# A change to a kernel

A Trainium2 kernel in Tile for eight cores. Each change is traced through the code before it is run; then its result is given, and at the end why.

## The inputs

From the reference program:

~~~python
kernel_name = 'mk_xattn_ffn_d1_seqx_r2_80f759'
_drawn_inputs = setup_float32
def setup_float32(seed: int=0):
    np.random.seed(seed)
    _w = jnp.asarray
    def _rec_inputs():
        import jax
        import jax.numpy as jnp
        _rk = jax.random.key(0)
        x = -0.000125 + 0.9999 * jax.random.normal(jax.random.fold_in(_rk, 1), (8, 100, 512), jnp.float32)
        _lenS = 100 - jax.random.randint(jax.random.fold_in(_rk, 7), (8,), 0, max(1, 100 // 4) + 1, jnp.int32)
        _lenS2 = 722 - jax.random.randint(jax.random.fold_in(_rk, 8), (8,), 0, max(1, 722 // 4) + 1, jnp.int32)
        _ctx_1024P = jax.random.normal(jax.random.fold_in(_rk, 11), (8, 16, 512), jnp.float32)
        _ctx_1024c = jax.random.dirichlet(jax.random.fold_in(_rk, 511), 0.3 * jnp.ones((16,), jnp.float32), (8, 722))
        _ctx_1024t = jnp.einsum('bsk,bkd->bsd', _ctx_1024c, _ctx_1024P)
        _ctx_1024t = _ctx_1024t * jax.lax.rsqrt(jnp.mean(jnp.square(_ctx_1024t)) + 1e-12) * 0.953939
        ctx_1024 = -1.78809e-06 + 0.0312453 * (_ctx_1024t + 0.3 * jax.random.normal(jax.random.fold_in(_rk, 611), (8, 722, 512), jnp.float32))
        return (x, ctx_1024)
    x, ctx_1024 = _rec_inputs()
    def _L0_xattn_setup():
        import jax, jax.numpy as jnp
        import numpy as np
        E, T, H, F = (16, 1024, 512, 2048)
        key = jax.random.key(0)
        kx, k1, k2, k3 = jax.random.split(key, 4)
        s = 1.0 / np.sqrt(H)
        return {'x': jax.random.normal(kx, (E, T, H), dtype=jnp.float32), 'w1': jax.random.normal(k1, (E, F, H), dtype=jnp.float32) * s, 'v1': jax.random.normal(k2, (E, F, H), dtype=jnp.float32) * s, 'w2': jax.random.normal(k3, (E, F, H), dtype=jnp.float32) * s}
    _L0_xattn_all = _L0_xattn_setup()
    _L0_xattn_in = {k: v for k, v in _L0_xattn_all.items() if k in ()}
    del _L0_xattn_all
    def _L0_ffn_setup():
        import jax, jax.numpy as jnp
        import numpy as np
        B, S, D, F, E = (2, 1024, 512, 1024, 16)
        key = jax.random.key(0)
        k = jax.random.split(key, 4)
        scale1 = float(np.sqrt(2.0 / D))
        scale2 = float(np.sqrt(2.0 / F))
        return {'h': jax.random.normal(k[0], (B, S, D), dtype=jnp.float32), 'router_w': jax.random.normal(k[1], (D, E), dtype=jnp.float32) * (1.0 / np.sqrt(D)), 'w1': jax.random.normal(k[2], (E, D, F), dtype=jnp.float32) * scale1, 'b1': jnp.zeros((E, F), dtype=jnp.float32), 'w2': jax.random.normal(k[3], (E, F, D), dtype=jnp.float32) * scale2, 'b2': jnp.zeros((E, D), dtype=jnp.float32)}
    _L0_ffn_all = _L0_ffn_setup()
    _L0_ffn_in = {k: v for k, v in _L0_ffn_all.items() if k in ('router_w', 'w1', 'b1', 'w2', 'b2')}
    del _L0_ffn_all
    return {'x': x, 'ctx_1024': ctx_1024, 'L0_ffn_router_w': _L0_ffn_in['router_w'], 'L0_ffn_w1': _L0_ffn_in['w1'], 'L0_ffn_b1': _L0_ffn_in['b1'], 'L0_ffn_w2': _L0_ffn_in['w2'], 'L0_ffn_b2': _L0_ffn_in['b2']}
def setup_float32(seed=0):
    import zlib
    import numpy as np
    out = dict(_drawn_inputs(seed))
    spreads = {'L0_ffn_b1': (0.0, 0.416), 'L0_ffn_b2': (0.0, 0.407)}
    factors = {}
    for name, (base, spread) in spreads.items():
        noise = np.random.default_rng([zlib.crc32(name.encode()), seed]).standard_normal(out[name].shape)
        drawn = base * np.exp(spread * noise) if base else spread * noise
        out[name] = jnp.asarray(drawn.astype(out[name].dtype))
    for name, factor in factors.items():
        out[name] = (out[name] * factor).astype(out[name].dtype)
    return out
def setup_inputs():
    return {k: jnp.asarray(v).astype(jnp.bfloat16) for k, v in setup_float32(0).items()}
~~~

## The kernel

This version passes the check below.

~~~python
import concourse.bass as bass
from concourse import mybir
from concourse.expressions import smax, smin
from concourse.replica_groups import get_cc_xor_peer_info
BF = mybir.dt.bfloat16
F32 = mybir.dt.float32
U32 = mybir.dt.uint32
I32 = mybir.dt.int32
ACT = mybir.ActivationFunctionType
ALU = mybir.AluOpType
AX = mybir.AxisListType
ET = mybir.EngineType
G = [list(range(8))]
MESH = ("core_a", "core_b", "hbm")
T, D, S, E, F = 100, 512, 722, 16, 1024
NB = 8
CAP = 256
W = CAP - 2
ROUND = 128
MORE = -(-(NB * T - W) // ROUND)
XW = T + E + 1
def input_shard_spec():
    return {
        "x": (MESH, None, None),
        "ctx_1024": (MESH, None, None),
        "L0_ffn_w1": (MESH, None, None),
        "L0_ffn_b1": (MESH, None),
        "L0_ffn_w2": (MESH, None, None),
    }
def kernel(tc, ins, outs):
    nc = tc.nc
    x, ctx = ins["x"], ins["ctx_1024"]
    rw, w1, b1 = ins["L0_ffn_router_w"], ins["L0_ffn_w1"], ins["L0_ffn_b1"]
    w2, b2 = ins["L0_ffn_w2"], ins["L0_ffn_b2"]
    out = outs[0]
    SB = [min(128, S - 128 * j) for j in range(6)]
    PE, AC, DV = ET.PE, ET.Activation, ET.DVE
    with tc.sbuf_pool(name="sb", bufs=1) as pool, tc.psum_pool(name="ps", bufs=1) as psp, \
            tc.manual_schedule(engines={PE, AC, DV, ET.Pool}):
        def sb(shape, dt, name):
            return pool.tile(shape, dt, name=name)
        def ps(shape, dt, name, bank):
            return psp.tile(shape, dt, name=name, tag=f"b{bank}")
        x_sb = sb([T, D], BF, "x_sb")
        nc.sync.dma_start(out=x_sb[:], in_=x[0])
        xw = sb([128, 4, XW], BF, "xw")
        ctx_sb = sb([128, 6, D], BF, "ctx_sb")
        cf = ctx[0]
        nc.vector.memset(xw[:, :, T + E:], 1.0)
        nc.scalar.dma_start(out=ctx_sb[:, 0:2, :], in_=cf[0:256].rearrange("(q p) d -> p q d", p=128))
        nc.sync.dma_start(out=ctx_sb[:, 2:4, :], in_=cf[256:512].rearrange("(q p) d -> p q d", p=128))
        nc.scalar.dma_start(out=ctx_sb[:, 4, :], in_=cf[512:640])
        rw_sb = sb([128, 4, E], BF, "rw_sb")
        nc.sync.dma_start(out=rw_sb[:], in_=rw[:, :].rearrange("(k p) e -> p k e", p=128))
        nc.sync.dma_start(out=ctx_sb[0:82, 5, :], in_=cf[640:722])
        w1_sb = sb([128, 2, 4, F], BF, "w1_sb")
        w2_sb = sb([128, 2, 8, D], BF, "w2_sb")
        b1_r = sb([16, 128], BF, "b1_r")
        b1_sb = sb([1, 2, F], BF, "b1_sb")
        b2_sb = sb([128, D], BF, "b2_sb")
        zero = sb([128, 512], BF, "zero")
        nc.vector.memset(zero[:], 0.0)
        ones = sb([128, CAP], BF, "ones")
        nc.vector.memset(ones[:], 1.0)
        ones32 = sb([T, 128], F32, "ones32")
        nc.vector.memset(ones32[:], 1.0)
        mhalf = sb([T, 1], F32, "mhalf")
        nc.vector.memset(mhalf[:], -0.5)
        qinc = sb([128, 2 * NB + 1], F32, "qinc")
        nc.vector.memset(qinc[:, 0:1], 1.0)
        qs = sb([128, NB], F32, "qs")
        nc.vector.memset(qs[:], 0.0)
        ohT = sb([128, T], BF, "ohT")
        nc.vector.memset(ohT[:], 0.0)
        nc.vector.memset(b2_sb[:], 0.0)
        ctxT = sb([128, 6, 4, 128], BF, "ctxT")
        nc.vector.memset(ctxT[:, 5, :, SB[5]:], 0.0)
        warm_in = sb([128, 1], F32, "warm_in")
        nc.vector.memset(warm_in[:], 0.0)
        dummy = sb([128, 1], F32, "dummy")
        nc.scalar.activation(out=dummy[:], in_=warm_in[:], func=ACT.Gelu_apprx_tanh)
        ident = sb([128, 128], BF, "ident")
        nc.gpsimd.affine_select(out=ident[:], in_=ones[:, :128], pattern=[[-1, 128]], compare_op=ALU.is_equal,
                                fill=0.0, base=0, channel_multiplier=1)
        tri = sb([T, T], BF, "tri")
        nc.gpsimd.affine_select(out=tri[:], in_=ones[:T, :T], pattern=[[1, T]], compare_op=ALU.is_gt,
                                fill=0.0, base=0, channel_multiplier=-1)
        iota_i = sb([128, CAP], I32, "iota_i")
        xall = [sb([128, NB, 256], BF, f"xall{i}") for i in range(2)]
        for i in range(2):
            nc.sync.dma_start(out=xall[i][96:].rearrange("p (a b) f -> p a (b f)", a=4), in_=zero[96:].unsqueeze(1).to_broadcast([32, 4, 512]))
        for e in range(2):
            for i in range(2):
                nc.sync.dma_start(out=w1_sb[:, e, :, i * 512:(i + 1) * 512],
                                  in_=w1[e, :, i * 512:(i + 1) * 512].rearrange("(k p) f -> p k f", p=128))
        nc.sync.dma_start(out=b2_sb[0:E, :], in_=b2[:, :])
        iota0 = sb([T, E], F32, "iota0")
        iotab = sb([128, CAP], BF, "iotab")
        iotac = sb([T, ROUND], BF, "iotac")
        def pool_setup():
            nc.gpsimd.iota(iota_i[:], pattern=[[1, CAP]], base=0, channel_multiplier=0)
            nc.gpsimd.tensor_copy(iota0[:], iota_i[:T, :E])
            nc.gpsimd.tensor_scalar(out=iotab[:], in0=iota_i[:], scalar1=1.0, scalar2=None, op0=ALU.add)
            nc.gpsimd.memset(iotab[:, W:], -1.0)
            nc.gpsimd.tensor_scalar(out=iotac[:], in0=iota_i[:T, :ROUND], scalar1=1.0, scalar2=None, op0=ALU.add)
        pool_setup()
        def ln_stats(srcs, name):
            st = sb([T, len(srcs), 6], F32, name + "_st")
            for i, src in enumerate(srcs):
                nc.vector.bn_stats(out=st[:, i], in_=src)
            mv = sb([T, 2], F32, name + "_mv")
            nc.vector.bn_aggr(out=mv[:], in_=st[:].rearrange("p a b -> p (a b)"))
            ve = sb([T, 1], F32, name + "_ve")
            nc.vector.tensor_scalar(out=ve[:], in0=mv[:, 1:2], scalar1=1e-5, scalar2=None, op0=ALU.add)
            rstd = sb([T, 1], F32, name + "_rstd")
            pw = nc.gpsimd.tensor_tensor(out=rstd[:], in0=ve[:], in1=mhalf[:], op=ALU.pow)
            nm = sb([T, 1], F32, name + "_nm")
            nc.vector.tensor_scalar(out=nm[:], in0=mv[:, 0:1], scalar1=-1.0, scalar2=None, op0=ALU.mult)
            return mv, rstd, nm, pw
        def warm(n, bank, cols=256):
            z = ps([128, cols], F32, "z", bank)
            for _ in range(n):
                nc.tensor.matmul(z[:], lhsT=zero[:, :128], rhs=zero[:, :cols], start=True, stop=True)
        warm(10, 7)
        xT_ps = ps([128, 4, T], BF, "xT_ps", 3)
        for k in range(4):
            nc.tensor.transpose(xT_ps[:, k], x_sb[:, k * 128:(k + 1) * 128], ident[:T, :T])
        nc.scalar.copy(xw[:, :, :T], xT_ps[:])
        mv1, rstd1, nm1, pw1 = ln_stats([x_sb[:]], "l1")
        nc.sync.dma_start(out=b1_r[:], in_=b1[:, :].rearrange("e (c p) -> (e c) p", p=128))
        nc.sync.dma_start(out=b1_sb[:], in_=b1[:, :].rearrange("(o e) f -> o e f", o=1))
        dg = sb([T, 2, T], F32, "dg")
        nc.vector.tensor_scalar(out=dg[:, 0], in0=ident[:T, :T], scalar1=nm1[:], scalar2=None, op0=ALU.mult)
        mc = sb([128, 2 * T], F32, "mc")
        csn = sb([T, E], F32, "csn")
        x1_ps = [ps([128, 2, XW], F32, f"x1_ps{p}", (4, 5, 3)[p]) for p in range(2)]
        t32 = sb([128, 6, T], F32, "t32")
        g32 = sb([128, 6, T], F32, "g32")
        h = sb([128, 6, T], BF, "h")
        c32 = sb([128, 6, E + 1], F32, "c32")
        chl = sb([128, 6, 2, E + 1], BF, "chl")
        def ctx_t(j, copy):
            n = SB[j]
            tp = ps([128, 4, 128], BF, "tp", j % 3)
            for k in range(4):
                nc.tensor.transpose(tp[:, k, :n], ctx_sb[:n, j, k * 128:(k + 1) * 128], ident[:n, :n])
            copy(ctxT[:, j, :, :n], tp[:, :, :n])
        def mm1(j):
            for k in range(4):
                nc.tensor.matmul(x1_ps[j // 2][:, j % 2], lhsT=ctxT[:, j, k], rhs=xw[:, k], start=(k == 0), stop=(k == 3))
        def act1(p, eng):
            xp, s = x1_ps[p], slice(2 * p, 2 * p + 2)
            for i in range(2):
                nc.vector.scalar_tensor_tensor(out=t32[:, 2 * p + i], in0=mc[:, :T], scalar=xp[:, i, T + E:], in1=xp[:, i, :T],
                                               op0=ALU.mult, op1=ALU.add)
            mrb = mc[:, T:2 * T].unsqueeze(1).to_broadcast([128, 2, T])
            nc.vector.tensor_tensor(out=t32[:, s], in0=t32[:, s], in1=mrb, op=ALU.mult)
            nc.scalar.copy(c32[:, s], xp[:, :, T:])
            nc.scalar.copy(chl[:, s, 0], xp[:, :, T:])
            nc.scalar.activation(out=g32[:, s], in_=t32[:, s], func=ACT.Gelu_apprx_tanh)
            nc.gpsimd.tensor_tensor(out=chl[:, s, 1], in0=c32[:, s], in1=chl[:, s, 0], op=ALU.subtract)
            eng.tensor_tensor(out=h[:, s], in0=t32[:, s], in1=g32[:, s], op=ALU.mult)
        def mm2(p):
            for i in range(2):
                j, n = 2 * p + i, SB[2 * p + i]
                for l in range(2):
                    nc.tensor.matmul(lg_ps, lhsT=h[:n, j], rhs=chl[:n, j, l], start=False, stop=(j == 5 and l == 1))
                nc.tensor.matmul(x2_ps, lhsT=h[:n, j], rhs=ctx_sb[:n, j], start=False, stop=(j == 5))
        vcopy, scopy = nc.vector.tensor_copy, nc.scalar.copy
        nc.vector.tensor_scalar(out=dg[:, 1], in0=ident[:T, :T], scalar1=rstd1[:], scalar2=None, op0=ALU.mult)
        ctx_t(0, scopy)
        ctx_t(1, vcopy)
        ctx_t(2, scopy)
        nc.vector.tensor_copy(xw[:, :, T:T + E], rw_sb[:])
        mc_ps = ps([128, 2 * T], F32, "mc_ps", 3)
        nc.tensor.matmul(mc_ps[:], lhsT=ones32[:], rhs=dg[:], start=True, stop=True)
        nc.vector.tensor_copy(mc[:], mc_ps[:])
        mm1(0)
        mm1(1)
        ctx_t(3, scopy)
        ctx_t(4, scopy)
        mm1(2)
        ctx_t(5, scopy)
        act1(0, nc.gpsimd)
        mm1(3)
        act1(1, nc.gpsimd)
        cs_ps = ps([T, E], F32, "cs_ps", 6)
        for k in range(4):
            nc.tensor.matmul(cs_ps[:], lhsT=ones[:, :T], rhs=xw[:, k, T:T + E], start=(k == 0), stop=(k == 3))
        x2_ps = ps([T, D], F32, "x2_ps", 0)[:]
        nc.tensor.matmul(x2_ps, lhsT=ident[:T, :T], rhs=x_sb[:], start=True, stop=False)
        x1_ps.append(ps([128, 2, XW], F32, "x1_ps2", 3))
        mm1(4)
        mm1(5)
        lg_ps = ps([T, E + 1], F32, "lg_ps", 4)[:]
        for k in range(4):
            nc.tensor.matmul(lg_ps, lhsT=xw[:, k, :T], rhs=xw[:, k, T:], start=(k == 0), stop=False)
        act1(2, nc.vector)
        nc.scalar.activation(out=dummy[:], in_=warm_in[:], func=ACT.Gelu)
        nc.vector.tensor_scalar(out=csn[:], in0=cs_ps[:], scalar1=-1.0 / D, scalar2=None, op0=ALU.mult)
        mm2(0)
        mm2(1)
        mm2(2)
        oall = sb([T, NB, 2], BF, "oall")
        with tc.collective(replica_groups=G, shared_outs=[oall[:], xall[0][:T], xall[1][:T]], sems=5, stream="o") as cc:
            nm2 = sb([T, 1], F32, "nm2")
            nc.vector.tensor_scalar(out=nm2[:], in0=lg_ps[:, E:], scalar1=-1.0 / D, scalar2=None, op0=ALU.mult)
            lg = sb([T, E], F32, "lg")
            nc.vector.scalar_tensor_tensor(out=lg[:], in0=csn[:], scalar=lg_ps[:, E:], in1=lg_ps[:, :E], op0=ALU.mult, op1=ALU.add)
            sq = sb([T, D], BF, "sq")
            ss = sb([T, 1], F32, "ss")
            nc.scalar.activation(out=sq[:], in_=x2_ps, func=ACT.Square, bias=nm2[:], accum_out=ss[:])
            mx = sb([T, 8], F32, "mx")
            nc.vector.max(mx[:], lg[:])
            mi = sb([T, 8], U32, "mi")
            nc.vector.max_index(mi[:], mx[:], lg[:])
            mif = sb([T, 1], F32, "mif")
            nc.vector.tensor_copy(mif[:], mi[:, 0:1])
            oh = sb([T, E], BF, "oh")
            nc.vector.tensor_scalar(out=oh[:], in0=iota0[:], scalar1=mif[:], scalar2=None, op0=ALU.is_equal)
            var2 = sb([T, 1], F32, "var2")
            nc.gpsimd.tensor_scalar(out=var2[:], in0=ss[:], scalar1=1.0 / D, scalar2=1e-5, op0=ALU.mult, op1=ALU.add)
            rstd2 = sb([T, 1], F32, "rstd2")
            nc.gpsimd.tensor_tensor(out=rstd2[:], in0=var2[:], in1=mhalf[:], op=ALU.pow)
            xn2 = [sb([T, 128], BF, f"xn2{k}") for k in range(4)]
            shift = sb([T, 1], F32, "shift")
            for k in range(2):
                nc.vector.tensor_scalar(out=xn2[k][:], in0=x2_ps[:, k * 128:(k + 1) * 128], scalar1=nm2[:], scalar2=rstd2[:],
                                        op0=ALU.add, op1=ALU.mult)
                if k == 0:
                    nc.vector.tensor_tensor(out=shift[:], in0=nm2[:], in1=rstd2[:], op=ALU.mult)
            for k in range(2, 4):
                nc.scalar.activation(out=xn2[k][:], in_=x2_ps[:, k * 128:(k + 1) * 128], func=ACT.Identity, scale=rstd2[:], bias=shift[:])
            incs = [cc.remote_dma_broadcast_einops(oall[:], oh[:].rearrange("p (s e) -> p s e", s=8), remote_sem=cc.sems[0],
                                                   rearrange="R p S e -> S p R e")]
            xk = [xall[k // 2][:T, :, (k % 2) * 128:(k % 2 + 1) * 128] for k in range(4)]
            for k in range(4):
                incs.append(cc.remote_dma_broadcast_einops(xk[k], xn2[k][:], remote_sem=cc.sems[1 + k], repeat="R p f -> S p R f"))
            for sem, inc, dst in zip(cc.sems, incs, [oall[:]] + xk):
                cc.wait_inc(sem, inc, acquire=[dst])
        part = [sb([128, NB, T], BF, f"part{i}") for i in range(4)]
        yr = [sb([128, NB, T], BF, f"yr{i}") for i in range(4)]
        fall = [sb([T, NB, 256], BF, f"fall{i}") for i in range(2)]
        fin = [sb([T, 256], BF, f"fin{i}") for i in range(2)]
        with tc.collective(replica_groups=G, shared_outs=[t[:] for t in yr + fall], sems=6, stream="r") as cc:
            z = sb([T, 1], F32, "z")
            nc.vector.tensor_scalar(out=z[:], in0=mx[:, 0:1], scalar1=rstd2[:], scalar2=0.5, op0=ALU.mult, op1=ALU.mult)
            th = sb([T, 1], F32, "th")
            gated = nc.scalar.activation(out=th[:], in_=z[:], func=ACT.Tanh)
            def after_tokens(dma):
                tc.add_manual_dep(dma.ins, gated.ins.name,
                                  mybir.DependencyInfo(mybir.DependencyClass.Sync, mybir.DependencyReason.DATA),
                                  reason="the tokens leave first")
            for i in range(2):
                for e in range(2):
                    after_tokens(nc.sync.dma_start(out=w2_sb[:, e, :, i * 256:(i + 1) * 256],
                                                   in_=w2[e, :, i * 256:(i + 1) * 256].rearrange("(k p) f -> p k f", p=128)))
            ovf = sb([128, 4, NB * T], BF, "ovf")
            after_tokens(nc.sync.dma_start(out=ovf[:].rearrange("p c (h t) -> p (c h) t", h=2),
                                           in_=zero[:, :4 * T].unsqueeze(1).to_broadcast([128, 8, 4 * T])))
            b1T = sb([128, 16], F32, "b1T")
            bt_ps = ps([128, 16 + T], BF, "bt_ps", 5)
            nc.tensor.transpose(bt_ps[:, :16], b1_r[:], ident[:16, :16])
            nc.tensor.transpose(bt_ps[:E, 16:], oh[:], ident[:T, :T])
            nc.scalar.copy(b1T[:], bt_ps[:, :16])
            nc.scalar.copy(ohT[:E], bt_ps[:E, 16:])
            x2 = sb([T, D], F32, "x2")
            nc.scalar.copy(x2[:], x2_ps)
            gps = [ps([128, 2 * CAP], F32, f"gp{k}", (2, 3, 4, 7)[k]) for k in range(4)]
            def clear(k):
                nc.tensor.matmul(gps[k][:], lhsT=zero[:, :128], rhs=zero[:], start=True, stop=True)
            for k in range(4):
                clear(k)
            oflat = oall[:].rearrange("p b e -> p e b")
            pc_ps = ps([128, 2, 2 * NB], F32, "pc_ps", 1)
            nc.tensor.matmul(pc_ps[:, 1], lhsT=ones[:T, :128], rhs=oflat, start=True, stop=True)
            nc.tensor.matmul(pc_ps[:T, 0], lhsT=tri[:], rhs=oflat, start=True, stop=True)
            bb_ps = ps([T, D], F32, "bb_ps", 5)
            nc.tensor.matmul(bb_ps[:], lhsT=ohT[:], rhs=b2_sb[:], start=True, stop=True)
            nc.vector.tensor_tensor_scan(out=qinc[:, 1:], data0=ones[:, :2 * NB], data1=pc_ps[:, 1], initial=1.0,
                                         op0=ALU.mult, op1=ALU.add)
            ci = sb([1, 6], I32, "ci")
            nc.gpsimd.tensor_scalar(out=ci[:, 0:2], in0=qinc[0:1, NB::NB], scalar1=-1.0, scalar2=1.0, op0=ALU.add, op1=ALU.max)
            nc.gpsimd.tensor_scalar(out=ci[:, 2:3], in0=qinc[0:1, NB:NB + 1], scalar1=-1.0, scalar2=float(W), op0=ALU.add, op1=ALU.min)
            cl = sb([1, 2], F32, "cl")
            nc.gpsimd.tensor_scalar(out=cl[:], in0=qinc[0:1, NB::NB], scalar1=-1.0, scalar2=float(W), op0=ALU.add, op1=ALU.min)
            nc.gpsimd.tensor_scalar(out=ci[:, 3:4], in0=qinc[0:1, 2 * NB:], scalar1=ROUND / 2 - 1.5 - W, scalar2=1.0 / ROUND,
                                    op0=ALU.add, op1=ALU.mult)
            nc.gpsimd.tensor_scalar(out=ci[:, 4:5], in0=cl[:, 0:1], scalar1=1.0, scalar2=None, op0=ALU.max)
            nc.gpsimd.tensor_tensor(out=cl[:, 1:2], in0=cl[:, 1:2], in1=cl[:, 0:1], op=ALU.subtract)
            nc.gpsimd.tensor_scalar(out=ci[:, 5:6], in0=cl[:, 1:2], scalar1=1.0, scalar2=None, op0=ALU.max)
            q = sb([T, 2 * NB], F32, "q")
            nc.vector.tensor_tensor(out=q[:], in0=pc_ps[:T, 0], in1=qinc[:T, :2 * NB], op=ALU.add)
            nc.vector.tensor_tensor(out=q[:].rearrange("p (e b) -> p e b", e=2), in0=q[:].rearrange("p (e b) -> p e b", e=2), in1=oflat, op=ALU.mult)
            nc.vector.tensor_tensor(out=qs[:T], in0=q[:, :NB], in1=q[:, NB:], op=ALU.add)
            P = sb([128, NB, CAP], BF, "P")
            for b in (NB - 1,):
                dist = sb([128, CAP], BF, f"dist{b}")
                nc.scalar.activation(out=dist[:], in_=iotab[:], func=ACT.Abs, scale=-1.0, bias=qs[:, b:b + 1])
                nc.scalar.activation(out=P[:, b], in_=dist[:], func=ACT.Relu, scale=-1.0, bias=1.0)
            for b in range(NB - 1):
                nc.vector.tensor_scalar(out=P[:, b], in0=iotab[:], scalar1=qs[:, b:b + 1], scalar2=None, op0=ALU.is_equal)
            def load(c, engines, hi, lo=0):
                return nc.values_load(ci[0:1, c:c + 1], engines=engines, min_val=lo, max_val=hi,
                                      skip_runtime_bounds_check_because="bounded where it is made")
            asr = [nc.scalar.shape_register(i) for i in range(2)]
            def act_shapes(a, b):
                nc.scalar.move_shape(asr, [[(1, a)], [(1, b)]])
            off = load(2, [DV], CAP)
            gate = sb([T, 1], F32, "gate")
            nc.vector.tensor_scalar(out=gate[:], in0=th[:], scalar1=0.5, scalar2=0.5, op0=ALU.mult, op1=ALU.add)
            res = sb([T, D], F32, "res")
            nc.vector.scalar_tensor_tensor(out=res[:], in0=bb_ps[:], scalar=gate[:], in1=x2[:], op0=ALU.mult, op1=ALU.add)
            PT = sb([128, 2, NB, T], BF, "PT")
            def slots_to_tokens(m):
                pt = ps([128, NB, T], BF, "pt", m)
                for b in range(NB):
                    nc.tensor.transpose(pt[:, b], P[:T, b, m * 128:(m + 1) * 128], ident[:T, :T])
                nc.vector.tensor_copy(PT[:, m], pt[:])
            xs = [sb([128, 4, CAP], BF, f"xs{e}") for e in range(2)]
            warm(2, 6, 512)
            sr = [nc.tensor.shape_register(i) for i in range(4)]
            def pe_shapes(a, b, o):
                nc.tensor.move_shape([sr[0], sr[1], sr[3]], [[(1, a)], [(1, b)], [(1, o)]])
            nAB = load(1, [PE, AC, DV], NB * T, 1)
            nc.tensor.move_shape([sr[2]], [[(1, smin(nAB, CAP))]])
            def gather(k, b):
                nc.tensor.matmul(gps[k][:, :CAP].shape_from_register(sr[2]), lhsT=xall[k // 2][:, b, (k % 2) * 128:(k % 2 + 1) * 128],
                                 rhs=P[:, b].shape_from_register(sr[2]), start=(b == 0), stop=(b == NB - 1))
            for b in range(NB):
                gather(0, b)
                gather(1, b)
            for k in (2, 3):
                for b in range(NB):
                    gather(k, b)
            nA = load(0, [PE, AC], NB * T, 1)
            nB = smax(nAB - nA, 1)
            pe_shapes(nA, nB, 1)
            act_shapes(nA, nB)
            P_o = sb([T, NB, ROUND], BF, "P_o")
            q_o = sb([T, NB], F32, "q_o")
            mask = sb([128, 2], F32, "mask")
            xr_o = sb([128, D], BF, "xr_o")
            x_o = sb([128, 4, ROUND], BF, "x_o")
            hr_o = sb([128, 2, F], BF, "hr_o")
            h_o = sb([128, 16, ROUND], BF, "h_o")
            y_o = sb([128, D], BF, "y_o")
            PT_o = sb([128, NB, T], BF, "PT_o")
            sem_o = tc.alloc_semaphore("further")
            def further(rounds, banks):
                V, M, A = nc.vector, nc.tensor, nc.scalar
                phases = []
                def phase(engine, *steps):
                    phases.append((engine, steps))
                def rows_of_tokens():
                    for i in range(2):
                        for b in range(NB):
                            last = M.matmul(banks[0][:, i * 256:(i + 1) * 256], lhsT=P_o[:, b], rhs=xall[i][:T, b],
                                            start=(b == 0), stop=(b == NB - 1))
                    return last
                def expert_of_slot():
                    for b in range(NB):
                        last = M.matmul(banks[1][:, 0:2], lhsT=P_o[:, b], rhs=oall[:, b], start=(b == 0), stop=(b == NB - 1))
                    return last
                def turned(bank, srcs, n, w):
                    for i, src in enumerate(srcs):
                        last = M.matmul(banks[bank][:, i * w:(i + 1) * w], lhsT=src, rhs=ident[:n, :n], start=True, stop=True)
                    return last
                def up(e, i):
                    M.matmul(banks[2 * e + i][:], lhsT=ones[0:1, :ROUND], rhs=b1_sb[:, e, i * 512:(i + 1) * 512], start=True, stop=False)
                    for k in range(4):
                        last = M.matmul(banks[2 * e + i][:], lhsT=x_o[:, k], rhs=w1_sb[:, e, k, i * 512:(i + 1) * 512],
                                        start=False, stop=(k == 3))
                    return last
                def down():
                    for i in range(16):
                        last = M.matmul(banks[0][:], lhsT=h_o[:, i], rhs=w2_sb[:, i // 8, i % 8], start=(i == 0), stop=(i == 15))
                    return last
                def back(c, g):
                    return M.matmul(banks[2 * (c % 2) + g][:, :4 * T], lhsT=y_o[:, c * 128:(c + 1) * 128],
                                    rhs=PT_o[:, 4 * g:4 * g + 4], start=True, stop=True)
                def add(c, g):
                    o = ovf[:, c, 4 * T * g:4 * T * (g + 1)]
                    return V.tensor_tensor(out=o, in0=o, in1=banks[2 * (c % 2) + g][:, :4 * T], op=ALU.add)
                ei = [(e, i) for e in range(2) for i in range(2)]
                phase(V, *[lambda b=b: V.tensor_scalar(out=P_o[:, b], in0=iotac[:], scalar1=q_o[:, b:b + 1], scalar2=None,
                                                       op0=ALU.is_equal) for b in range(NB)])
                phase(M, rows_of_tokens, expert_of_slot,
                      *[lambda g=g: turned(2 + g, [P_o[:, 4 * g + b] for b in range(4)], T, T) for g in range(2)])
                phase(V, lambda: V.tensor_copy(xr_o[:], banks[0][:]), lambda: V.tensor_copy(mask[:], banks[1][:, 0:2]),
                      *[lambda g=g: V.tensor_copy(PT_o[:, 4 * g:4 * g + 4].rearrange("p b t -> p (b t)"), banks[2 + g][:, :4 * T])
                        for g in range(2)])
                phase(M, lambda: turned(0, [xr_o[:, k * 128:(k + 1) * 128] for k in range(4)], 128, 128))
                phase(V, lambda: V.tensor_copy(x_o[:].rearrange("p k n -> p (k n)"), banks[0][:]))
                phase(M, *[lambda e=e, i=i: up(e, i) for e, i in ei])
                phase(A, *[lambda e=e, i=i: A.activation(out=hr_o[:, e, i * 512:(i + 1) * 512], in_=banks[2 * e + i][:],
                                                         func=ACT.Gelu, scale=mask[:, e:e + 1]) for e, i in ei])
                phase(M, *[lambda e=e, i=i: turned(2 * e + i, [hr_o[:, e, i * 512 + c * 128:i * 512 + (c + 1) * 128] for c in range(4)],
                                                   128, 128) for e, i in ei])
                phase(A, *[lambda e=e, i=i: A.copy(h_o[:, 8 * e + 4 * i:8 * e + 4 * i + 4].rearrange("p c n -> p (c n)"),
                                                   banks[2 * e + i][:]) for e, i in ei])
                phase(M, down)
                phase(A, lambda: A.copy(y_o[:], banks[0][:]))
                for half in range(2):
                    cg = [(2 * half + c, g) for c in range(2) for g in range(2)]
                    phase(M, *[lambda c=c, g=g: back(c, g) for c, g in cg])
                    phase(V, *[lambda c=c, g=g: add(c, g) for c, g in cg])
                phase(V, lambda: V.tensor_scalar(out=q_o[:], in0=q_o[:], scalar1=-float(ROUND), scalar2=None, op0=ALU.add))
                total = sum(len(steps) for _, steps in phases)
                with nc.Fori(0, rounds, engines=[PE, AC, DV]) as i:
                    count = 0
                    for engine, steps in phases:
                        engine.wait_ge(sem_o, i * total + count)
                        for step in steps:
                            step().then_inc(sem_o, 1)
                        count += len(steps)
            with tc.If(nAB > W):
                cA, cB = load(4, [PE, AC], W, 1), load(5, [PE, AC], W, 1)
                pe_shapes(cA, cB, 5 * T)
                act_shapes(cA, cB)
                rounds = load(3, [PE, AC, DV], MORE, 1)
                nc.vector.tensor_scalar(out=q_o[:], in0=qs[:T], scalar1=-float(W), scalar2=None, op0=ALU.add)
                banks = [ps([128, 2 * CAP], F32, "bank_o", k) for k in (5, 6, 0, 1)]
                with tc.tile_critical(name="further", sync_engine=DV):
                    further(rounds, banks)
            for k in range(4):
                gp = gps[k]
                nc.scalar.activation(out=xs[0][:, k].shape_from_register(asr[0]), in_=gp[:, :CAP].shape_from_register(asr[0]), func=ACT.Copy)
                nc.vector.tensor_copy(xs[1][:, k], gp[:, bass.ds(off, CAP)])
            slots_to_tokens(0)
            hT = [sb([128, 8, CAP], BF, f"hT{e}") for e in range(2)]
            order = [(c + 1 - e, e) for c in range(-1, 8) for e in range(2) if 0 <= c + 1 - e < 8]
            for n, (c, e) in enumerate(order):
                if n == 11:
                    slots_to_tokens(1)
                i = n % 6
                hp = gps[i][:, :CAP] if i < 4 else ps([128, CAP], F32, "hp", i + 1)[:]
                for k in range(4):
                    nc.tensor.matmul(hp.shape_from_register(sr[e]), lhsT=w1_sb[:, e, k, c * 128:(c + 1) * 128],
                                     rhs=xs[e][:, k].shape_from_register(sr[e]), start=(k == 0), stop=(k == 3))
                nc.scalar.activation(out=hT[e][:, c].shape_from_register(asr[e]), in_=hp.shape_from_register(asr[e]),
                                     func=ACT.Gelu, bias=b1T[:, 8 * e + c:8 * e + c + 1])
            ysb = sb([128, 2, 4, 128], BF, "ysb")
            yT = sb([128, 4, 2 * CAP], BF, "yT")
            def stage2(c):
                ya = ps([128, CAP], F32, "ya", (5, 6)[c % 2])
                yb = gps[c]
                for e, y in enumerate((ya, yb)):
                    yd = y[:, :CAP].shape_from_register(sr[e])
                    for k in range(8):
                        nc.tensor.matmul(yd, lhsT=w2_sb[:, e, k, c * 128:(c + 1) * 128],
                                         rhs=hT[e][:, k].shape_from_register(sr[e]), start=(k == 0), stop=(k == 7))
                nc.scalar.activation(out=yT[:, c, :CAP].shape_from_register(asr[0]), in_=ya[:].shape_from_register(asr[0]), func=ACT.Copy)
                nc.vector.tensor_copy(yT[:, c, bass.ds(off, CAP)], yb[:, :CAP])
            def y_rows(c):
                tp = ps([128, 2, 128], BF, "typ", c % 2)
                for m in range(2):
                    nc.tensor.transpose(tp[:, m], yT[:, c, m * 128:(m + 1) * 128], ident[:])
                scopy(ysb[:, :, c], tp[:])
            def ungather(c):
                for g, (b0, bz) in enumerate(((0, 5), (5, NB))):
                    up = ps([128, bz - b0, T], F32, "up", ((2, 3), (4, 5), (6, 2), (3, 4))[c][g])
                    for m in range(2):
                        nc.tensor.matmul(up[:], lhsT=ysb[:, m, c], rhs=PT[:, m, b0:bz], start=(m == 0), stop=(m == 1 and g == 1))
                    o = ovf[:, c, b0 * T:bz * T]
                    if g:
                        nc.vector.tensor_tensor(out=part[c][:, b0:], in0=up[:], in1=o.rearrange("p (b t) -> p b t", t=T), op=ALU.add)
                    else:
                        nc.tensor.matmul(up[:].rearrange("p b t -> p (b t)").shape_from_register(sr[3]), lhsT=ident[:],
                                         rhs=o.shape_from_register(sr[3]), start=False, stop=True)
                        scopy(part[c][:, :bz], up[:])
            stage2(0)
            stage2(1)
            y_rows(0)
            stage2(2)
            y_rows(1)
            ungather(0)
            stage2(3)
            y_rows(2)
            ungather(1)
            y_rows(3)
            ungather(2)
            ungather(3)
            def to_rank0(H):
                sem = cc.sems[4 + H]
                scopy(fall[H][:, 0], fin[H][:])
                for arm in tc.SwitchCoreId([ET.Pool, ET.SP], n=128):
                    r = arm.logical % 8
                    peers = [get_cc_xor_peer_info(arm.logical - r + q, q, node_id_4=arm.node_id_4) for q in range(8)]
                    if r == 0:
                        cc.wait_inc(sem, sum(bin(p.peer_dma_mask).count("1") for p in peers[1:]), acquire=[fall[H][:]])
                        nc.sync.dma_start(out=out[:, :, H * 256:(H + 1) * 256].rearrange("b t d -> t b d"), in_=fall[H][:])
                    else:
                        p = peers[r]
                        cc.remote_dma(fall[H][:, r], fin[H][:], remote_sem=sem, pid=p.peer_pid,
                                      routing_id=p.peer_routing_id, dma_engine_mask=p.peer_dma_mask)
            for c in range(4):
                inc = cc.remote_dma_broadcast_einops(yr[c][:], part[c][:], remote_sem=cc.sems[c], rearrange="R p S f -> S p R f")
                cc.wait_inc(cc.sems[c], inc, acquire=[yr[c][:]])
            for p, bank in (((0, 1), 7), ((2,), 0), ((3,), 1)):
                sm = ps([T, len(p), 128], F32, "sm", bank)
                for j, c in enumerate(p):
                    for b in range(NB):
                        nc.tensor.matmul(sm[:, j], lhsT=yr[c][:, b], rhs=ident[:], start=(b == 0), stop=(b == NB - 1))
                lo, hi, H = p[0] * 128, (p[-1] + 1) * 128, p[0] // 2
                nc.vector.scalar_tensor_tensor(out=fin[H][:, lo - 256 * H:hi - 256 * H], in0=sm[:].rearrange("t c d -> t (c d)"),
                                               scalar=gate[:], in1=res[:, lo:hi], op0=ALU.mult, op1=ALU.add)
                if p[-1] % 2:
                    to_rank0(H)
~~~

## The check

Each version is built for the chip and then run in the instruction-level simulator with its race detector on. The run must end, and the outputs must be finite and agree with the reference within bounds. A version can fail by a data race, a semaphore race, a deadlock, NaN or inf, wrong values, a read of memory that it has not written, or a refusal by the build. The simulator fills memory that was never written with NaN and refuses most reads of bytes that still belong to an earlier tile. Tile gives a tile its slot at its first write; tiles of one tag take their slots in the order in which the code first writes them, while other ready work may be reordered; a deadlock over slots is found when the kernel is built.

## Change 1, to the kernel above

~~~diff
--- before.py
+++ after.py
@@ -263,9 +263,6 @@
             nc.tensor.transpose(bt_ps[:, :16], b1_r[:], ident[:16, :16])
             nc.tensor.transpose(bt_ps[:E, 16:], oh[:], ident[:T, :T])
             nc.scalar.copy(b1T[:], bt_ps[:, :16])
-            nc.scalar.copy(ohT[:E], bt_ps[:E, 16:])
-            x2 = sb([T, D], F32, "x2")
-            nc.scalar.copy(x2[:], x2_ps)
             gps = [ps([128, 2 * CAP], F32, f"gp{k}", (2, 3, 4, 7)[k]) for k in range(4)]
             def clear(k):
                 nc.tensor.matmul(gps[k][:], lhsT=zero[:, :128], rhs=zero[:], start=True, stop=True)
@@ -275,13 +272,12 @@
             pc_ps = ps([128, 2, 2 * NB], F32, "pc_ps", 1)
             nc.tensor.matmul(pc_ps[:, 1], lhsT=ones[:T, :128], rhs=oflat, start=True, stop=True)
             nc.tensor.matmul(pc_ps[:T, 0], lhsT=tri[:], rhs=oflat, start=True, stop=True)
-            bb_ps = ps([T, D], F32, "bb_ps", 5)
-            nc.tensor.matmul(bb_ps[:], lhsT=ohT[:], rhs=b2_sb[:], start=True, stop=True)
+            warm(3, 6, 512)
             nc.vector.tensor_tensor_scan(out=qinc[:, 1:], data0=ones[:, :2 * NB], data1=pc_ps[:, 1], initial=1.0,
                                          op0=ALU.mult, op1=ALU.add)
             ci = sb([1, 6], I32, "ci")
-            nc.gpsimd.tensor_scalar(out=ci[:, 0:2], in0=qinc[0:1, NB::NB], scalar1=-1.0, scalar2=1.0, op0=ALU.add, op1=ALU.max)
-            nc.gpsimd.tensor_scalar(out=ci[:, 2:3], in0=qinc[0:1, NB:NB + 1], scalar1=-1.0, scalar2=float(W), op0=ALU.add, op1=ALU.min)
+            nc.vector.tensor_scalar(out=ci[:, 0:2], in0=qinc[0:1, NB::NB], scalar1=-1.0, scalar2=1.0, op0=ALU.add, op1=ALU.max)
+            nc.vector.tensor_scalar(out=ci[:, 2:3], in0=qinc[0:1, NB:NB + 1], scalar1=-1.0, scalar2=float(W), op0=ALU.add, op1=ALU.min)
             cl = sb([1, 2], F32, "cl")
             nc.gpsimd.tensor_scalar(out=cl[:], in0=qinc[0:1, NB::NB], scalar1=-1.0, scalar2=float(W), op0=ALU.add, op1=ALU.min)
             nc.gpsimd.tensor_scalar(out=ci[:, 3:4], in0=qinc[0:1, 2 * NB:], scalar1=ROUND / 2 - 1.5 - W, scalar2=1.0 / ROUND,
@@ -300,6 +296,9 @@
                 nc.scalar.activation(out=P[:, b], in_=dist[:], func=ACT.Relu, scale=-1.0, bias=1.0)
             for b in range(NB - 1):
                 nc.vector.tensor_scalar(out=P[:, b], in0=iotab[:], scalar1=qs[:, b:b + 1], scalar2=None, op0=ALU.is_equal)
+            nc.scalar.copy(ohT[:E], bt_ps[:E, 16:])
+            x2 = sb([T, D], F32, "x2")
+            nc.scalar.copy(x2[:], x2_ps)
             def load(c, engines, hi, lo=0):
                 return nc.values_load(ci[0:1, c:c + 1], engines=engines, min_val=lo, max_val=hi,
                                       skip_runtime_bounds_check_because="bounded where it is made")
@@ -307,10 +306,6 @@
             def act_shapes(a, b):
                 nc.scalar.move_shape(asr, [[(1, a)], [(1, b)]])
             off = load(2, [DV], CAP)
-            gate = sb([T, 1], F32, "gate")
-            nc.vector.tensor_scalar(out=gate[:], in0=th[:], scalar1=0.5, scalar2=0.5, op0=ALU.mult, op1=ALU.add)
-            res = sb([T, D], F32, "res")
-            nc.vector.scalar_tensor_tensor(out=res[:], in0=bb_ps[:], scalar=gate[:], in1=x2[:], op0=ALU.mult, op1=ALU.add)
             PT = sb([128, 2, NB, T], BF, "PT")
             def slots_to_tokens(m):
                 pt = ps([128, NB, T], BF, "pt", m)
@@ -318,7 +313,6 @@
                     nc.tensor.transpose(pt[:, b], P[:T, b, m * 128:(m + 1) * 128], ident[:T, :T])
                 nc.vector.tensor_copy(PT[:, m], pt[:])
             xs = [sb([128, 4, CAP], BF, f"xs{e}") for e in range(2)]
-            warm(2, 6, 512)
             sr = [nc.tensor.shape_register(i) for i in range(4)]
             def pe_shapes(a, b, o):
                 nc.tensor.move_shape([sr[0], sr[1], sr[3]], [[(1, a)], [(1, b)], [(1, o)]])
@@ -333,6 +327,8 @@
             for k in (2, 3):
                 for b in range(NB):
                     gather(k, b)
+            bb_ps = ps([T, D], F32, "bb_ps", 5)
+            nc.tensor.matmul(bb_ps[:], lhsT=ohT[:], rhs=b2_sb[:], start=True, stop=True)
             nA = load(0, [PE, AC], NB * T, 1)
             nB = smax(nAB - nA, 1)
             pe_shapes(nA, nB, 1)
@@ -428,6 +424,10 @@
                 nc.scalar.activation(out=xs[0][:, k].shape_from_register(asr[0]), in_=gp[:, :CAP].shape_from_register(asr[0]), func=ACT.Copy)
                 nc.vector.tensor_copy(xs[1][:, k], gp[:, bass.ds(off, CAP)])
             slots_to_tokens(0)
+            gate = sb([T, 1], F32, "gate")
+            nc.vector.tensor_scalar(out=gate[:], in0=th[:], scalar1=0.5, scalar2=0.5, op0=ALU.mult, op1=ALU.add)
+            res = sb([T, D], F32, "res")
+            nc.vector.scalar_tensor_tensor(out=res[:], in0=bb_ps[:], scalar=gate[:], in1=x2[:], op0=ALU.mult, op1=ALU.add)
             hT = [sb([128, 8, CAP], BF, f"hT{e}") for e in range(2)]
             order = [(c + 1 - e, e) for c in range(-1, 8) for e in range(2) if 0 <= c + 1 - e < 8]
             for n, (c, e) in enumerate(order):
~~~

### Trace

1. The hunks, in order.
 (a) Drops the `ohT[:E]` copy, the `x2` tile and its copy from `x2_ps` (bank 0) near `bt_ps` (bank 5).
 (b) Drops the `bb_ps` tile (tag b5) and its matmul; adds `warm(3, 6, 512)` (bank 6); moves the writes of `ci[:, 0:2]` and `ci[:, 2:3]` from Pool to DVE.
 (c) Re-adds the `ohT` and `x2` copies on ACT after the `P` builds.
 (d) Drops `gate` and `res`.
 (e) Drops `warm(2, 6, 512)`.
 (f) Re-adds `bb_ps` (tag b5) and its matmul after the gathers, before `nA`.
 (g) Re-adds `gate` and `res` after `slots_to_tokens(0)`, hence after `with tc.If(nAB > W)`.

2. Hunks (a) and (c). Does any reader of `ohT` or `x2` now come before its writer? `ohT` is read only by the `bb_ps` matmul, now after the gathers, later in the text than the copy. `x2` is read only by `res`, later still. Rows 16 and up of `ohT` come from `nc.vector.memset(ohT[:], 0.0)`, and those of `b2_sb` from its memset, so all 128 contraction rows are written.

 Bank 0: `x2_ps` now lives until the moved copy. The next writers of tag b0 are `bank_o` for k=0 in the If and `pt` with m=0 after it. The copy precedes both, and its ACT predecessors need only `iotab` and `qs`. Nothing there waits on bank 0.

3. Bank 5 before the gathers. `bt_ps` is written by two transposes and read by the `b1T` and `ohT` copies. `bb_ps` takes the slot after the second copy. Could PE wait on ACT while ACT waits on PE? The ACT copy waits for `P[:, 7]`, thus for `qs`, which DVE makes from `pc_ps`; those matmuls come earlier on PE. No circle here.

4. Hunk (b), `ci`. Columns 0:2 and 2:3 are now DVE writes and 3:6 stay Pool writes. The operands are SBUF on partition 0, fp32 in and int32 out; the values are whole numbers well below 2^24, exact in DVE's fp32 arithmetic. `qinc` is produced by the scan just before on DVE, and Tile draws that read-after-write. Each `load` reads a column whose writer stands earlier in the code. This closes.

5. Hunks (b) and (e), bank 6. `z` is [128, 512] fp32, 2048 bytes, one bank. The earlier owner `cs_ps` is released by the `csn` operation on DVE, well before. Next on tag b6 comes `bank_o` for k=6, then `hp` at i=5. Three matmuls with `start=True` and no reader leave nothing pending. Nothing goes wrong in this bank.

6. Hunks (f) and (g) with the If. Owners of tag b5, with `bufs=1`, in the order of first write: `bt_ps`, `bb_ps`, then `bank_o` from `banks = [ps([128, 2 * CAP], F32, "bank_o", k) for k in (5, 6, 0, 1)]`, then `hp` at i=4, `ya`, and `up`.

 Question: when is `bb_ps` released? Its only reader is `nc.vector.scalar_tensor_tensor(out=res[:], in0=bb_ps[:], ...)`. Before the change that line stood ahead of the If; now it stands after `slots_to_tokens(0)`.

7. Following the slot. `banks[0]` is first written by `rows_of_tokens` in `further`, inside the If's critical block. That write needs tag b5, so it needs the `res` operation to be done.

 The `res` operation is on DVE. `tc.manual_schedule(engines={PE, AC, DV, ET.Pool})` keeps DVE in code order, and the If uses DVE: the `q_o` subtraction is there, the critical block has `sync_engine=DV`, and `further` runs DVE phases. So `res` comes after the If on DVE. The If is also scheduled as one unit, so `res` cannot be interleaved into it.

 The If waits on the release of `bb_ps`, the release waits on `res`, and `res` waits on the If: a cycle.

8. Could the cycle be avoided at run time when `nAB <= W`? The slot is assigned while the kernel is built, and the body is built whether or not it is taken. With 100 tokens from each of eight cores over 16 experts, the branch may well be skipped, but that does not help the allocation. Could `bank_o` use another slot? The tag is `f"b{bank}"` in a pool with one buffer, so no.

9. Remaining places. `gate` moved with `res`; `th` is written early by ACT. `res` is next read by the `fin` operations at the end, after the new position. `hp` at i=4 would take bank 5 after `res`, which is in order by itself. `slots_to_tokens(0)` needs banks 0 and `P`, both settled.

10. Weighing. The one fault found is in hunk (g): the only read of `bb_ps` crosses the If whose `bank_o` needs the same single slot b5. It is met on every schedule, while the kernel is built, before any value is computed. The forecast is a deadlock over the PSUM slot.

Verdict before the run: it deadlocks (chance of passing: 4 in 100).

### Result

The version deadlocked.

~~~text
concourse.bass_interp.DeadlockException: Deadlock detected!
Tile bank_o_539 (needed by I-516, BassTileConditionalBlock from kernel.py::413) is waiting for a slot of tag 'b5' of pool 'ps' (bufs=1); all of that tag's slots are held by bb_ps_487.
If the tiles on a line above must be live at the same time, raise bufs= for their tag or give some of them another tag.
Core 0, ins I-741, InstActivation from kernel.py::424 deadlocked waiting for instruction I-532, InstMoveShape from kernel.py::307 to start in instruction I-741
Core 0, ins I-741, InstActivation from kernel.py::424 deadlocked waiting for instruction I-516, BassTileConditionalBlock from kernel.py::413 to start in instruction I-741
Core 0, ins I-742, InstTensorCopy from kernel.py::425 deadlocked waiting for instruction I-741, InstActivation from kernel.py::424 to complete in instruction I-742
Core 0, ins I-742, InstTensorCopy from kernel.py::425 deadlocked waiting for instruction I-516, BassTileConditionalBlock from kernel.py::413 to start in instruction I-742
Core 0, ins I-743, InstActivation from kernel.py::424 deadlocked waiting for instruction I-532, InstMoveShape from kernel.py::307 to start in instruction I-743
Core 0, ins I-743, InstActivation from kernel.py::424 deadlocked waiting for instruction I-741, InstActivation from kernel.py::424 to start in instruction I-743
Core 0, ins I-744, InstTensorCopy from kernel.py::425 deadlocked waiting for instruction I-743, InstActivation from kernel.py::424 to complete in instruction I-744
Core 0, ins I-744, InstTensorCopy from kernel.py::425 deadlocked waiting for instruction I-742, InstTensorCopy from kernel.py::425 to start in instruction I-744
Core 0, ins I-745, InstActivation from kernel.py::424 deadlocked waiting for i
~~~

## Trying a fix

Steps 6 and 7 found it: `bank_o_539`, needed by block I-516, waits for tag 'b5' (bufs=1), held by `bb_ps_487`. Its only reader, the `res` operation, stands behind the If on DVE. A repair must put that read between the `bb_ps` matmul and the If.

~~~diff
--- before.py
+++ after.py
@@ -411,4 +411,8 @@
                             step().then_inc(sem_o, 1)
                         count += len(steps)
+            gate = sb([T, 1], F32, "gate")
+            nc.vector.tensor_scalar(out=gate[:], in0=th[:], scalar1=0.5, scalar2=0.5, op0=ALU.mult, op1=ALU.add)
+            res = sb([T, D], F32, "res")
+            nc.vector.scalar_tensor_tensor(out=res[:], in0=bb_ps[:], scalar=gate[:], in1=x2[:], op0=ALU.mult, op1=ALU.add)
             with tc.If(nAB > W):
                 cA, cB = load(4, [PE, AC], W, 1), load(5, [PE, AC], W, 1)
@@ -425,8 +429,4 @@
                 nc.vector.tensor_copy(xs[1][:, k], gp[:, bass.ds(off, CAP)])
             slots_to_tokens(0)
-            gate = sb([T, 1], F32, "gate")
-            nc.vector.tensor_scalar(out=gate[:], in0=th[:], scalar1=0.5, scalar2=0.5, op0=ALU.mult, op1=ALU.add)
-            res = sb([T, D], F32, "res")
-            nc.vector.scalar_tensor_tensor(out=res[:], in0=bb_ps[:], scalar=gate[:], in1=x2[:], op0=ALU.mult, op1=ALU.add)
             hT = [sb([128, 8, CAP], BF, f"hT{e}") for e in range(2)]
             order = [(c + 1 - e, e) for c in range(-1, 8) for e in range(2) if 0 <= c + 1 - e < 8]
~~~

With `res` in front of the If, `bb_ps` is released before `bank_o` asks for b5. `res` waits for the `bb_ps` matmul behind the gathers, but those need only `P` operations that stand earlier on DVE and ACT, so no new circle arises. Tags b6, b0 and b1 are free by then, through `csn`, the `x2` copy and the `q` addition. The remaining risk is a second fault in the moved `ci` writes, which looks small. Chance of passing: 90 in 100.

The patched version passed the check.

The run confirms that reading `bb_ps` ahead of the If cures the fault; nothing was run on a chip. It gives up the place of `gate` and `res` behind the If. "must put that read between" is too narrow: tile, matmul and reader could all follow the If. The gathers do not need "only `P` operations": they also read `xall` and the count `nAB`. Tag b6 was last held by the reader-less `z`, not freed "through `csn`".

## Why change 1 failed

Pool `ps` has `bufs=1`, so each tag holds one live tile, freed after that tile's last use. A conditional block is scheduled as one unit, so a tile that the block needs a slot from must be finished with before it. In the first kernel `res` was computed ahead of the If, so tag `b5` was already free when `bank_o` asked for it. Change 1 put `res` behind the If on DVE, which `tc.manual_schedule` keeps in code order, while the `bb_ps` matmul stayed ahead of it.

On a chip. The build stops while the instructions are being ordered, so no program exists and nothing reaches a chip.

The trace in hindsight. The forecast was right, and by the true cause; steps 6 and 7 decided it. Step 8 is borne out too: the failure came from the conditional block itself, while the kernel was built.

Two statements are incomplete, and neither bears on the verdict. Step 2 says that the ACT predecessors of the `x2` copy need only `iotab` and `qs`, but the `ohT` copy just ahead of it also reads `bt_ps`, which PE writes earlier. The `b5` list in step 6 starts at `bt_ps` and leaves out the earlier `x1_ps1`, which takes bank 5 by `(4, 5, 3)[p]`; its readers stand well before. The moves that closed in steps 2, 4 and 5 remain in the patched version, which passed with all of them together.

To carry over. When a change moves the last reader of a PSUM tile past a conditional block, list the tags that the block's own tiles take. With `bufs=1`, a tile written before the block and read after it, on an engine that the block uses and that `tc.manual_schedule` keeps in code order, must not share a tag with any tile inside, even if the branch is rarely taken.
